# A change to a kernel

A Trainium2 kernel in Tile. Each change is traced through the code before it is run; then its result is given, and at the end why.

## The inputs

From the reference program:

~~~python
kernel_name = 'mk_gnn_resnorm_d4_gnn_r16_2a0c18'
~~~

The reference program's inputs, by name, type and shape:

~~~text
x: float32 [6250, 128]
src: int32 [100000]
dst: int32 [100000]
edge_attr_16: float32 [100000, 16]
edge_type_8: int32 [100000]
edge_weight: float32 [100000]
L0_gnn_W: float32 [128, 128]
L0_gnn_edge_w: float32 [16, 128]
L0_gnn_b: float32 [128]
L1_gnn_weight: float32 [8, 128, 128]
L1_gnn_bias: float32 [128]
L2_gnn_mlp_w1: float32 [256, 64]
L2_gnn_mlp_b1: float32 [64]
L2_gnn_mlp_w2: float32 [64, 1]
L2_gnn_mlp_b2: float32 [1]
L2_gnn_conv_w: float32 [128, 128]
L2_gnn_conv_b: float32 [128]
L3_gnn_W1: float32 [4, 128, 128]
L3_gnn_b1: float32 [4, 128]
L3_gnn_W2: float32 [4, 128, 128]
L3_gnn_b2: float32 [4, 128]
~~~

## The kernel

This version passes the check below. Parts that the changes do not touch are left out, as marked.

~~~python
from contextlib import ExitStack
import concourse.bass as bass
import concourse.tile as tile
from concourse import mybir
from concourse.masks import make_identity
from concourse._compat import with_exitstack
F32 = mybir.dt.float32
F16 = mybir.dt.float16
F8 = mybir.dt.float8e4
I32 = mybir.dt.int32
AF = mybir.ActivationFunctionType
ALU = mybir.AluOpType
AX = mybir.AxisListType
PSUM = bass.MemoryType.PSUM
DRAM = bass.MemoryType.DRAM
P = 128
N = 6250
E = 100000
D = 128
NREL = 8
HID = 64
NLAY = 4
ADIM = 16
EPS = 1e-5
NC = (E + P - 1) // P
NCP = 784
NB = 13
NPAD = NB * 512
NROW = (N + P - 1) // P * P
STEP = 8
BACK = 60
WIN = 128
NBLK = (N + P - 1) // P
NBP = 56
SB = 256
NSB = (N + SB - 1) // SB
MARG = 8
G8 = 6
CPS = SB // STEP
SLOT_MAX = 15
# ... lines 41 to 46 stand in the diff
    return min(4, (N - 512 * b + P - 1) // P)
@with_exitstack
def gnn_kernel(ctx: ExitStack, tc: tile.TileContext, I, out):
    nc = tc.nc
    const = ctx.enter_context(tc.tile_pool(name="const", bufs=1))
    res = ctx.enter_context(tc.tile_pool(name="res", bufs=1))
    dr = ctx.enter_context(tc.tile_pool(name="dr", bufs=1, space=DRAM))
    wk = ps = None
    def pool_(name, bufs=1):
        return tc.tile_pool(name=name, bufs=bufs, reuse_waits="tile")
    def psum_(name):
        return tc.tile_pool(name=name, bufs=2, space=PSUM, reuse_waits="tile")
    def dtile(shape, dt, name):
        return dr.tile(shape, dt, name=name)
    src_i = const.tile([P, NCP], I32, name="src_i")
    nc.scalar.dma_start(src_i, I["src"])
    def load(name, shape, ap, eng=None):
        t = const.tile(shape, F32, name=name)
# ... lines 65 to 70 left out
    w0 = load("w0", [P, D], I["L0_gnn_W"])
    ident = const.tile([P, P], F32, name="ident")
    make_identity(nc, ident)
    iota = const.tile([P, P], F32, name="iota")
    nc.gpsimd.iota(iota, pattern=[[1, P]], base=0, channel_multiplier=0,
                   allow_small_or_imprecise_dtypes=True)
    pid = const.tile([P, 3], F32, name="pid")
    for k, base in enumerate((0, 1, P + 1)):
        nc.gpsimd.iota(pid[:, k:k + 1], pattern=[[0, 1]], base=base, channel_multiplier=1,
                       allow_small_or_imprecise_dtypes=True)
    zlhs = const.tile([P, P], F16, name="zlhs")
    nc.vector.memset(zlhs, 0.0)
    zrhs = const.tile([P, 512], F16, name="zrhs")
    nc.vector.memset(zrhs, 0.0)
    ones = const.tile([P, P], F32, name="ones")
    nc.vector.memset(ones, 1.0)
    T0 = dtile([NROW, D], F32, "T0")
    T1 = dtile([NROW * NREL, D], F32, "T1")
    XD = dtile([NPAD, D], F32, "XD")
    TXT = dtile([NPAD, D], F32, "TXT")
# ... lines 91 to 96 stand in the diff
        return t[512 * b:512 * b + P * n, :].rearrange("(k p) w -> p k w", p=P)
    def table0(b):
        n = nblocks(b)
        xt = wk.tile([P, 512], F32, name="xt", tag="xt", bufs=3)
        nc.sync.dma_start(xt, I["xT"][:, 512 * b:512 * (b + 1)])
        pm = ps.tile([P, 4, D], F32, name="pm", tag="n")
        for k in range(n):
            nc.tensor.matmul(pm[:, k, :], xt[:, P * k:P * (k + 1)], w0, start=True, stop=True)
        o = wk.tile([P, 4, D], F32, name="o0", tag="y")
        nc.scalar.copy(o[:, :n], pm[:, :n])
# ... lines 107 to 119 left out
    def rsqrt(r, v, t):
# ... lines 121 to 124 left out
        nc.vector.tensor_scalar(t, t, -0.5, 1.5, op0=ALU.mult, op1=ALU.add)
        nc.vector.tensor_mul(r, r, t)
    def layernorm(o, y, n):
        st = wk.tile([P, 4, 6], F32, name="st")
        mv = wk.tile([P, 4, 2], F32, name="mv")
        for k in range(n):
            nc.vector.bn_stats(st[:, k, :], y[:, k, :])
        for k in range(n):
            nc.vector.bn_aggr(mv[:, k, :], st[:, k, :])
        ve = wk.tile([P, 4], F32, name="ve")
        nc.vector.tensor_scalar(ve[:, :n], mv[:, :n, 1], EPS, None, op0=ALU.add)
        r = wk.tile([P, 4], F32, name="r")
        t = wk.tile([P, 4], F32, name="t")
        rsqrt(r[:, :n], ve[:, :n], t[:, :n])
        for k in range(n):
            nc.vector.tensor_scalar(o[:, k, :], y[:, k, :], mv[:, k, 0:1], r[:, k:k + 1],
                                    op0=ALU.subtract, op1=ALU.mult)
    def res_norm(o, b, pT, x, func, bias):
        n = nblocks(b)
        sT = wk.tile([P, 512], F32, name="sT", tag="sT")
        nc.scalar.activation(sT, pT, func, bias=bias, scale=1.0)
# ... lines 146 to 148 left out
        layernorm(o, y, n)
    def cols_of(x, n):
        pt = to_cols(x, n)
        xt = wk.tile([P, 4, D], F32, name="xc", tag="sT")
        nc.scalar.copy(xt[:, :n], pt[:, :n])
        return xt
    def residual(table):
        ahead = {}
        def get(b):
            for k in (b, b + 1):
                if k < NB and k not in ahead:
                    ahead[k] = wk.tile([P, 4, D], F32, name="xr")
                    n = nblocks(k)
                    nc.scalar.dma_start(ahead[k][:, :n], rows(table, k, D))
            return ahead[b]
        return get
    def table1(b, x):
        n = nblocks(b)
        xt = cols_of(x, n)
        for k in range(n):
            o = wk.tile([P, NREL, D], F32, name="o1")
            for h in range(2):
# ... lines 171 to 174 left out
                else:
                    nc.scalar.copy(o[:, 4 * h:4 * h + 4, :], pm)
            r0 = (512 * b + P * k) * NREL
            nc.sync.dma_start(T1[r0:r0 + P * NREL, :].rearrange("(p r) w -> p r w", r=NREL), o)
    def split(o, y, scale):
        nc.scalar.activation(o[0], y, AF.Copy, scale=scale)
        nc.vector.scalar_tensor_tensor(o[1], y, scale, o[0], op0=ALU.mult, op1=ALU.subtract)
    def node0(get):
        def f(b, pT):
# ... lines 184 to 186 left out
            nc.sync.dma_start(rows(XD, b, D), o[:, :n])
            table1(b, o)
        return f
    def node1(get):
        def f(b, pT):
            n = nblocks(b)
            o = wk.tile([P, 4, D], F32, name="xo")
            res_norm(o, b, pT, get(b), AF.Relu, b1)
            nc.sync.dma_start(rows(XD, b, D), o[:, :n])
# ... lines 196 to 198 left out
            for k in range(n):
# ... lines 200 to 202 left out
                nc.scalar.copy(ot[:, k, :], pm[:, 2 * HID:2 * HID + D])
            split([AB[:, 4 * b:4 * b + n, h, :] for h in range(2)], ab[:, :n], sab[:, 0:1])
            nc.sync.dma_start(rows(TXT, b, D), ot[:, :n])
        return f
    def gather(t, table, idx):
        nc.gpsimd.indirect_dma_start(out=t, out_offset=None, in_=table,
                                     in_offset=bass.IndirectOffsetOnAxis(ap=idx, axis=0))
    touch = {}
    for c in range(NC):
# ... lines 212 to 214 left out
    def windows():
        acc = {}
        def scatter(c, lhsT, oh):
            w = STEP * c - BACK
            for b in [b for b in touch if c in (touch[b][0], touch[b][-1]) or touch[b][0] < c < touch[b][-1]]:
                if c == touch[b][0]:
                    acc[b] = ps.tile([P, 512], F32, name="acc", tag="acc")
                    nc.tensor.matmul(acc[b], zlhs, zrhs, start=True, stop=False, skip_group_check=True)
                lo, hi = max(w, 512 * b), min(w + WIN, 512 * (b + 1))
# ... lines 224 to 227 left out
    def onehot(c, weight=None):
        oh = wk.tile([P, WIN], F32, name="oh", bufs=8)
# ... lines 230 to 236 left out
    def pass0(node, gp, bg):
        sc = windows()
        for g in range(NCP // 8):
# ... lines 240 to 242 left out
            for j in range(2):
# ... lines 244 to 247 left out
                G = gp.tile([P, 4, D], F32, name="G")
# ... lines 249 to 257 left out
    def pass1(node, gp, bg):
        sc = windows()
        for c0 in range(0, NC, 4):
            bg(c0)
            cs = range(c0, min(c0 + 4, NC))
            G = gp.tile([P, 4, D], F32, name="G")
# ... lines 264 to 268 left out
    def sort(pool):
        for J in range(NSB):
            c0 = CPS * J - MARG
            k0, k1 = max(0, -c0), min(8 * G8, NCP - c0)
# ... lines 273 to 318 left out
            for g in range(ng):
                os_ = pool.tile([P, P, 8], F16, name="os", bufs=3)
                nc.vector.tensor_tensor(os_, iow[:, :P, :], sl8[:, g, None, :].to_broadcast([P, P, 8]), op=ALU.is_equal)
# ... lines 322 to 325 left out
            nc.scalar.copy(sdl[:, J, :, :NBLK], put[:, :2 * NBLK].rearrange("p (h w) -> p h w", h=2))
            yield
            pt = ps.tile([NBLK, 2, P], F32, name="ptr", tag="bg")
            for h in range(2):
                nc.tensor.matmul(pt[:, h, :], sdl[:, J, h, :NBLK], ident16, start=True, stop=True)
            sr = pool.tile([NBLK, 2, P], F16, name="sr", bufs=2)
            nc.scalar.copy(sr, pt)
            nc.sync.dma_start(SD[J].rearrange("h i s -> i h s"), sr)
            yield
    def build(pool):
        for J in range(NSB):
            ct = pool.tile([P, NBLK, SB], F8, name="ct", bufs=2)
            od = OD[P * J:P * (J + 1), :]
            tot = ps.tile([P, 512], F32, name="tot", tag="bga", bufs=1)
            nc.tensor.matmul(tot, zlhs, zrhs, start=True, stop=False, skip_group_check=True)
            for i0 in range(0, NBLK, 8):
                n = min(8, NBLK - i0)
                oh_s = pool.tile([P, P, 8], F16, name="oh_s", bufs=2)
                oh_d = pool.tile([P, SB * 8], F8, name="oh_d", bufs=3)[:, :SB * n].rearrange("p (w c) -> p w c", c=n)
                nc.vector.tensor_tensor(oh_s[:, :, :n], iow[:, :P, :n],
                                        sdl[:, J, 0, None, i0:i0 + n].to_broadcast([P, P, n]), op=ALU.is_equal)
                yield
                nc.vector.tensor_tensor(oh_d, iow[:, :, :n], sdl[:, J, 1, None, i0:i0 + n].to_broadcast([P, SB, n]),
                                        op=ALU.is_equal, saturate=False)
                nc.sync.dma_start(od[:, SB * i0:SB * (i0 + n)], oh_d.rearrange("p w c -> p (w c)"))
                yield
                for c0 in range(0, n, 2):
                    m = min(2, n - c0)
                    pc = ps.tile([P, 2, SB], F32, name="pc", tag="bg")
                    for h in range(m):
                        i = i0 + c0 + h
                        own = 0 <= i - 2 * J < 2
                        nc.tensor.matmul(pc[:, h, :], oh_s[:, :, c0 + h], oh_d[:, :, c0 + h], start=True, stop=not own)
                        if own:
                            nc.tensor.matmul(pc[:, h, P * (i - 2 * J):P * (i - 2 * J + 1)], ident16, ident16,
                                             start=False, stop=True)
                        nc.tensor.matmul(tot[:, i:i + 1], oh_s[:, :, c0 + h], ones16[:, :1], start=False, stop=False,
                                         skip_group_check=True)
                        nc.tensor.matmul(tot[:1, P:P + SB], ones16[:, :1], oh_d[:, :, c0 + h], start=False,
                                         stop=(i == NBLK - 1), skip_group_check=True)
                    nc.scalar.activation(ct[:, i0 + c0:i0 + c0 + m, :], pc[:, :m], AF.Copy, saturate=False)
                    yield
            nc.sync.dma_start(CD[P * J:P * (J + 1), :], ct.rearrange("p i w -> p (i w)"))
            nc.vector.tensor_tensor(seen[:, 0, :], seen[:, 0, :], tot[:, :NBLK], op=ALU.add)
            nc.vector.tensor_tensor(seen[:, 1, :], seen[:, 1, :], tot[:, :NBLK], op=ALU.max)
            md = pool.tile([1, 1], F32, name="md")
            nc.vector.tensor_reduce(md, tot[:1, P:P + SB], AX.X, ALU.max)
            nc.vector.tensor_tensor(stat[:, 0:1], stat[:, 0:1], md, op=ALU.max)
            yield
    def paced(gen, steps, total):
        done = 0
        def bg(c):
            nonlocal done
            while done < steps * c // total:
                done += 1
                next(gen, None)
        return bg
    def pow2(sc, u):
        nc.vector.tensor_scalar(u, u, 1.01, 2.0 ** -100, op0=ALU.mult, op1=ALU.max)
        e = wk.tile([1, 2], I32, name="se")
        nc.vector.tensor_scalar(e[:, 1:2], u.bitcast(I32), 0x7F800000, None, op0=ALU.bitwise_and)
        nc.vector.tensor_scalar(e[:, 0:1], e[:, 1:2], -1.0, float(0x7F000000), op0=ALU.mult, op1=ALU.add)
        s = wk.tile([1, 2], F32, name="sf")
        nc.vector.tensor_scalar(s[:, 0:1], e[:, 0:1].bitcast(F32), 2.0 ** 14, None, op0=ALU.mult)
        nc.vector.tensor_scalar(s[:, 1:2], e[:, 1:2].bitcast(F32), 2.0 ** -14, None, op0=ALU.mult)
        pb = ps.tile([P, 512], F32, name="psc", tag="n")
        nc.tensor.matmul(pb[:, :2], ones[:1, :], s, start=True, stop=True)
        nc.vector.tensor_copy(sc, pb[:, :2])
    def max_to_one(o, t):
        m = wk.tile([P, 1], F32, name="mx")
        nc.vector.tensor_reduce(m, t, AX.X, ALU.max)
        pt = ps.tile([P, P], F32, name="pmx", tag="n")
        nc.tensor.transpose(pt[:1, :], m, ident)
        nc.vector.tensor_reduce(o, pt[:1, :], AX.X, ALU.max)
    def scales2():
        aw = wk.tile([P, 2 * HID + D], F32, name="aw", tag="sT")
        nc.scalar.activation(aw, w2cat, AF.Abs)
        am = wk.tile([1, 2 * HID], F32, name="am")
        nc.scalar.activation(am, mb1[:1], AF.Abs)
# ... lines 405 to 407 left out
        nc.vector.scalar_tensor_tensor(u, pc[:1, :2 * HID], LNMAX, am, op0=ALU.mult, op1=ALU.add)
        v = wk.tile([1, 2], F32, name="v2")
        nc.vector.tensor_reduce(v[:, 0:1], u, AX.X, ALU.max)
        nc.vector.tensor_reduce(v[:, 1:2], pc[:1, 2 * HID:2 * HID + D], AX.X, ALU.max)
        nc.vector.tensor_scalar(v[:, 1:2], v[:, 1:2], LNMAX, None, op0=ALU.mult)
        pow2(sab, v[:, 0:1])
        pow2(sxt, v[:, 1:2])
    def bounds3():
        aw1 = wk.tile([P, NLAY, D], F32, name="aw1", tag="sT")
        aw2 = wk.tile([P, NLAY, D], F32, name="aw2", tag="y")
        ab1 = wk.tile([P, NLAY], F32, name="ab1")
        ab2 = wk.tile([1, NLAY, D], F32, name="ab2", tag="sT")
        nc.scalar.activation(aw1, w31, AF.Abs)
        nc.scalar.activation(aw2, w32, AF.Abs)
        nc.scalar.activation(ab1, b31, AF.Abs)
        nc.scalar.activation(ab2, b32r[:1], AF.Abs)
        pc = ps.tile([P, 512], F32, name="pbc", tag="n")
        for l in range(NLAY):
            nc.tensor.matmul(pc[:, l:l + 1], aw1[:, l, :], ones[:, :1], start=True, stop=True)
        cs = wk.tile([P, NLAY], F32, name="cs1")
        nc.vector.tensor_copy(cs, pc[:, :NLAY])
        pa = ps.tile([P, 4, D], F32, name="pba", tag="n")
        for l in range(NLAY):
            nc.tensor.matmul(pa[:1, l, :], cs[:, l:l + 1], aw2[:, l, :], start=True, stop=True)
        nc.vector.tensor_reduce(ca, pa[:1], AX.X, ALU.max)
        pb = ps.tile([P, 4, D], F32, name="pbb", tag="n")
        for l in range(NLAY):
            nc.tensor.matmul(pb[:1, l, :], ab1[:, l:l + 1], aw2[:, l, :], start=True, stop=True)
# ... lines 436 to 442 stand in the diff
        else:
            max_to_one(u, big)
        nc.vector.scalar_tensor_tensor(u, stat[:, 0:1], 1.0, u, op0=ALU.add, op1=ALU.mult)
        nc.vector.tensor_mul(u, u, ca[:, l:l + 1])
        nc.vector.tensor_add(u, u, cbx[:, l:l + 1])
        pow2(sc, u)
    def halves(pool, J, h, name, pids):
        bc = pool.tile([P, len(h), NBLK * P], F16, name="bc", bufs=2)
        a = SD[J]
        nc.sync.dma_start(bc, bass.AP(tensor=a.tensor, offset=a.offset, ap=[[0, P], [1, len(h) * NBLK * P]]))
        for i0, i1 in ((0, 24), (24, NBLK)):
            ts = []
            for k, (hk, q) in enumerate(pids):
                t = pool.tile([P, 25, P], F16, name=f"{name}{k}", bufs=2)
                nc.vector.tensor_scalar(t[:, :i1 - i0].rearrange("p i s -> p (i s)"), bc[:, hk, P * i0:P * i1],
                                        pid[:, q:q + 1], None, op0=ALU.is_equal)
                ts.append(t)
            yield i0, i1, ts
    def edge_weights(pool):
        dg = [ps.tile([16, 13, 2, 16], F32, name=f"dg{k}", tag=f"dg{k}", bufs=1) for k in range(2)]
        for J in range(NSB):
            for i0, i1, (st, o0, o1) in halves(pool, J, (0, 1), "oh", ((0, 1), (1, 1), (1, 2))):
                for g0 in range(i0, i1, 8):
                    n = min(8, i1 - g0)
                    ph = ps.tile([P, 8, HID], F32, name="ph", tag="h", bufs=4)
                    for k in range(n):
                        i = g0 + k
                        parts = [(st, i, 0), (o0, 2 * J, HID)] + ([(o1, 2 * J + 1, HID)] if 2 * J + 1 < NBLK else [])
                        for q, (t, blk, f) in enumerate(parts):
                            for h in range(2):
                                nc.tensor.matmul(ph[:, k, :], t[:, i - i0, :], AB[:, blk, h, f:f + HID],
                                                 start=(q == 0 and h == 0), stop=(q == len(parts) - 1 and h == 1))
                    g = wk.tile([P, 8, HID], F32, name="ge")
# ... lines 476 to 482 stand in the diff
        for k, (j0, j1) in enumerate(((0, 13), (13, NSB))):
            nc.vector.tensor_reduce(dw[:, j0:j1, :], dg[k][:, :j1 - j0].rearrange("p j h l -> p j l h"), AX.X, ALU.add)
        nc.sync.dma_start(DEG[0].rearrange("(j h l) -> h j l", h=16, l=16), dw)
        dgr = pool.tile([NBLK, P], F32, name="dgr")
        nc.sync.dma_start(dgr, DEG[0, :NBLK * P].rearrange("(i p) -> i p", p=P))
        nc.vector.tensor_scalar(dgr, dgr, 1.0, None, op0=ALU.add)
        dr_, dt = pool.tile([NBLK, P], F32, name="dr_"), pool.tile([NBLK, P], F32, name="dt")
        rsqrt(dr_, dgr, dt)
        pt = ps.tile([P, 512], F32, name="pdt", tag="n")
        nc.tensor.transpose(pt[:, :NBLK], dr_, ident[:NBLK, :NBLK])
        for h in range(2):
            nc.vector.tensor_scalar(dinv[:, h, :], pt[:, :NBLK], sxt[:, h:h + 1], None, op0=ALU.mult)
    def degrees(pool, dg, J0):
        nc.scalar.activation(ew[:, J0:J0 + ZB, :], zed[:, J0:J0 + ZB, :], AF.Sigmoid, bias=mb2, scale=1.0)
        e2 = pool.tile([P, 2, ZB, NBP], F16, name="e2")
        split([e2[:, h] for h in range(2)], ew[:, J0:J0 + ZB, :], 1.0)
        def each(t):
            return t.rearrange("p (g c) -> p g c", c=8)[:, :, None, :].to_broadcast([P, NBP // 8, 16, 8])
        tab = iow[:, None, :16, :].to_broadcast([P, NBP // 8, 16, 8])
        for J in range(J0, J0 + ZB):
            dh = pool.tile([P, NBP // 8, 16, 8], F16, name="dh", bufs=2)
            nc.vector.tensor_tensor(dh, tab, each(dpart[:, 0, J, :]), op=ALU.is_equal)
            dl = pool.tile([P, 3, NBP // 8, 16, 8], F16, name="dl", bufs=2)
            nc.vector.tensor_tensor(dl[:, 2], tab, each(dpart[:, 1, J, :]), op=ALU.is_equal)
# ... lines 507 to 511 left out
    def messages(pool):
        tx = pool.tile([P, NBLK, 2, D], F16, name="tx")
        get, getx = residual(TXT), residual(XD)
        late = []
        def prepare(i):
            xr = get(i // 4)
            split([tx[:, i, h, :] for h in range(2)], xr[:, i % 4, :], dinv[:, 0, i:i + 1])
        def later():
            while late:
                late.pop(0)()
        def scatter(acc, od, i0, n, gs, w, first):
            def f():
                for k in range(n):
                    i = i0 + k
                    g, c = i // 8, i % 8
                    m = min(8, NBLK - 8 * g)
                    oh = od[:, SB * 8 * g:SB * (8 * g + m)].rearrange("p (w c) -> p w c", c=m)[:, :w, c]
                    for h in range(2):
                        nc.tensor.matmul(acc[:, :w], gs[:, h, k, :], oh, start=(first and k == 0 and h == 0), stop=False)
            return f
        def finish(J, acc, w):
            def f():
                kb = w // P
                for k in range(kb):
                    for h in range(2):
                        nc.tensor.matmul(acc[:, P * k:P * (k + 1)], tx[:, 2 * J + k, h, :], ident16, start=False,
                                         stop=(k == kb - 1 and h == 1))
                sT = wk.tile([P, SB], F32, name="s2")
                nc.scalar.copy(sT[:, :w], acc[:, :w])
                pt = to_rows(sT, kb)
                y = wk.tile([P, 2, D], F32, name="y2")
                for k in range(kb):
                    nc.vector.scalar_tensor_tensor(y[:, k, :], pt[:, k, :], dinv[:, 1, 2 * J + k:2 * J + k + 1], cb,
                                                   op0=ALU.mult, op1=ALU.add)
                xr = getx(J // 2)
                k0 = 2 * (J % 2)
                nc.vector.tensor_add(y[:, :kb], y[:, :kb], xr[:, k0:k0 + kb])
                o = wk.tile([P, 4, D], F32, name="xo")
# ... lines 550 to 555 stand in the diff
        for J in range(NSB):
            w = min(SB, NROW - SB * J)
            od = pool.tile([P, ODW], F8, name="od", bufs=2)
            nc.sync.dma_start(od, OD[P * J:P * (J + 1), :])
            acc = ps.tile([P, 512], F32, name="acc2", tag="acc")
            for i0, i1, (st,) in halves(pool, J, (0,), "os", ((0, 1),)):
                for g0 in range(i0, i1, 4):
                    n = min(4, i1 - g0)
                    if J == 0:
                        for i in range(g0 + 4, min(g0 + 8, NBLK)):
                            prepare(i)
                    pg = ps.tile([P, 4, D], F32, name="pg", tag="g", bufs=4)
                    for k in range(n):
# ... lines 569 to 624 stand in the diff
        zero = big.tile([P, 512], F32, name="zero")
        nc.vector.memset(zero, 0.0)
        X = [big.tile([P, 4, D], F32, name=f"X{b}") for b in range(NB)]
        XT_ = [big.tile([P, 4, D], F32, name=f"Xt{b}") for b in range(NB)]
        HT = [big.tile([P, 512], F32, name=f"Ht{b}") for b in range(NB)]
        ewt = big.tile([P, NCP], F32, name="ewt")
        degc = big.tile([P, 4 * NB], F32, name="degc")
        dv = big.tile([P, 4 * NB], F32, name="dv")
        dt = big.tile([P, 4 * NB], F32, name="dvt")
        TA = dtile([NROW, HID], F32, "TA")
        TB = dtile([NROW, HID], F32, "TB")
        TX = dtile([NROW, D], F32, "TX")
        T3 = [dtile([NROW, D], F32, f"T3_{i}") for i in range(2)]
        ACC = dtile([NPAD + P, D], F32, "ACC")
        dst_i = big.tile([P, NCP], I32, name="dst_i")
        nc.sync.dma_start(dst_i, I["dst"])
        dstf = big.tile([P, NCP], F32, name="dstf")
        nc.vector.tensor_copy(dstf, dst_i)
        di2 = big.tile([P, NCP], I32, name="di2")
        nc.vector.tensor_scalar(di2, dstf, 0.0, None, op0=ALU.max)
        lower = big.tile([P, P], F32, name="lower")
        nc.vector.tensor_scalar(lower, iota, pid[:, 0:1], None, op0=ALU.is_lt)
        trash = big.tile([P, 1], F32, name="trash")
        nc.vector.tensor_scalar(trash, pid[:, 0:1], float(TRASH), None, op0=ALU.add)
# ... lines 649 to 656 left out
        def add(i, msg):
            dc = pick(wk.tile([P, 1], F32, name="g_dc"), dstf[:, bass.ds(i, 1)], F32)
            pd = ps.tile([P, P], F32, name="g_pd", tag="n")
            nc.tensor.transpose(pd, dc.to_broadcast([P, P]), ident)
            M = wk.tile([P, P], F32, name="g_M")
            nc.vector.tensor_scalar(M, pd, dc, None, op0=ALU.is_equal)
# ... lines 663 to 667 left out
            nc.vector.tensor_reduce(f[:, 0:1], q, AX.X, ALU.add)
            nc.vector.tensor_scalar(f[:, 1:2], f[:, 0:1], 0.0, None, op0=ALU.is_equal)
            nc.vector.scalar_tensor_tensor(f[:, 1:2], dc, 0.0, f[:, 1:2], op0=ALU.is_ge, op1=ALU.mult)
# ... lines 671 to 675 left out
            gather(A, ACC, di)
# ... lines 677 to 680 left out
        def gath(i, table, idx, w=D):
            ix = pick(wk.tile([P, 1], I32, name="g_ix"), idx[:, bass.ds(i, 1)], I32)
            G = wk.tile([P, w], F32, name=f"g_G{w}")
            gather(G, table, ix)
            return G
        def finish(node):
            for b in range(NB):
                ar = wk.tile([P, 4, D], F32, name="g_ar")
                nc.sync.dma_start(ar, ACC[512 * b:512 * (b + 1), :].rearrange("(k p) w -> p k w", p=P))
                pT = ps.tile([P, 512], F32, name="g_pT", tag="acc")
                for k in range(4):
                    nc.tensor.transpose(pT[:, P * k:P * (k + 1)], ar[:, k, :], ident)
                node(b, pT)
        def weighted(i, G, wt):
            m = wk.tile([P, D], F32, name="g_m")
            wc = pick(wk.tile([P, 1], F32, name="g_wc"), wt[:, bass.ds(i, 1)], F32)
            nc.vector.tensor_scalar(m, G, wc, None, op0=ALU.mult)
            return m
        def g_node0(b, pT):
            res_norm(X[b], b, pT, X[b], AF.Identity, b0)
            table1(b, X[b])
        def g_node1(b, pT):
            res_norm(X[b], b, pT, X[b], AF.Relu, b1)
            n = nblocks(b)
            xt = cols_of(X[b], n)
            ab = wk.tile([P, 4, D], F32, name="ab")
            for k in range(n):
# ... lines 708 to 710 left out
                nc.scalar.copy(XT_[b][:, k, :], pm[:, 2 * HID:2 * HID + D])
            nc.sync.dma_start(rows(TA, b, HID), ab[:, :n, :HID])
            nc.sync.dma_start(rows(TB, b, HID), ab[:, :n, HID:])
        def g_deg(b, a):
            n = nblocks(b)
            r = wk.tile([1, 512], F32, name="g_row")
            nc.scalar.copy(r, a[:1, :])
# ... lines 718 to 720 left out
            nc.vector.tensor_scalar(degc[:, 4 * b:4 * b + n], pd[:, :n], 1.0, None, op0=ALU.add)
        def g_node2(b, pT):
            n = nblocks(b)
            sT = wk.tile([P, 512], F32, name="sT", tag="sT")
            nc.scalar.copy(sT, pT)
# ... lines 726 to 729 left out
            for k in range(n):
                nc.vector.scalar_tensor_tensor(y[:, k, :], t[:, k, :], dv[:, 4 * b + k:4 * b + k + 1], cb,
                                               op0=ALU.mult, op1=ALU.add)
            nc.vector.tensor_add(y[:, :n], y[:, :n], X[b][:, :n])
            layernorm(X[b], y, n)
            nc.sync.dma_start(rows(T3[0], b, D), X[b][:, :n])
            pt2 = to_cols(X[b], n)
            nc.scalar.copy(HT[b][:, :P * n], pt2[:, :n].rearrange("p k w -> p (k w)"))
        def g_node3(l):
            def f(b, pT):
                n = nblocks(b)
                w = P * n
                hT = wk.tile([P, 512], F32, name="hT", tag="sT")
                nc.vector.tensor_add(hT[:, :w], pT[:, :w], HT[b][:, :w])
                p1 = ps.tile([P, 512], F32, name="p1", tag="n")
                nc.tensor.matmul(p1[:, :w], w31[:, l, :], hT[:, :w], start=True, stop=True)
                yT = wk.tile([P, 512], F32, name="yT")
                nc.scalar.activation(yT[:, :w], p1[:, :w], AF.Relu, bias=b31[:, l:l + 1], scale=1.0)
                p2 = ps.tile([P, 4, D], F32, name="p2", tag="n")
# ... lines 749 to 751 left out
                for k in range(n):
                    nc.vector.tensor_add(y[:, k, :], p2[:, k, :], b32r[:, l, :])
                if l < NLAY - 1:
                    nc.sync.dma_start(rows(T3[(l + 1) % 2], b, D), y[:, :n])
                    p3 = ps.tile([P, 512], F32, name="p3", tag="n")
                    nc.tensor.matmul(p3[:, :w], w32[:, l, :], yT[:, :w], start=True, stop=True)
                    nc.scalar.activation(HT[b][:, :w], p3[:, :w], AF.Identity, bias=b32[:, l:l + 1], scale=1.0)
                else:
                    nc.vector.tensor_add(y[:, :n], y[:, :n], X[b][:, :n])
                    o = wk.tile([P, 4, D], F32, name="of", tag="xo")
                    layernorm(o, y, n)
                    for k in range(n):
                        r0 = 512 * b + P * k
                        m = min(P, N - r0)
                        nc.sync.dma_start(out[r0:r0 + m, :], o[:m, k, :])
            return f
        for b in range(NB):
            nc.scalar.dma_start(X[b], I["x"][512 * b:512 * (b + 1), :].rearrange("(k p) w -> p k w", p=P))
        clear()
        with tc.For_i(0, NCP // 8, 1) as g:
            at = wk.tile([P, P], F32, name="g_at")
            nc.sync.dma_start(at, I["attr"][:, bass.ds(g * P, P)])
            for j in range(2):
                pe = ps.tile([P, 4, D], F32, name="g_pe", tag="e", bufs=1)
                edge_ew(at, pe, j)
                for k in range(4):
                    i = g * 8 + (4 * j + k)
                    G = gath(i, T0, src_i)
                    m = wk.tile([P, D], F32, name="g_m")
                    nc.vector.tensor_mul(m, G, pe[:, k, :])
                    add(i, m)
        finish(g_node0)
        clear()
        with tc.For_i(0, NCP, 1) as i:
            add(i, weighted(i, gath(i, T1, idx1), norm))
        finish(g_node1)
        clear()
        with tc.For_i(0, NCP, 1) as i:
            ga = gath(i, TA, src_i, HID)
            ix = pick(wk.tile([P, 1], I32, name="g_ix2"), di2[:, bass.ds(i, 1)], I32)
            gb = wk.tile([P, HID], F32, name="g_gb")
            gather(gb, TB, ix)
# ... lines 794 to 800 left out
            nc.vector.tensor_reduce(z, q, AX.X, ALU.add)
            w = wk.tile([P, 1], F32, name="g_w")
            nc.scalar.activation(w, z, AF.Sigmoid, bias=mb2, scale=1.0)
            nc.vector.tensor_copy(ewt[:, bass.ds(i, 1)], w)
            m = wk.tile([P, D], F32, name="g_m")
            nc.vector.tensor_scalar(m, ones, w, None, op0=ALU.mult)
            add(i, m)
        finish(g_deg)
        rsqrt(dv[:, :NBLK], degc[:, :NBLK], dt[:, :NBLK])
        for b in range(NB):
            n = nblocks(b)
            for k in range(n):
                nc.vector.tensor_scalar(XT_[b][:, k, :], XT_[b][:, k, :], dv[:, 4 * b + k:4 * b + k + 1], None,
                                        op0=ALU.mult)
            nc.sync.dma_start(rows(TX, b, D), XT_[b][:, :n])
        clear()
        with tc.For_i(0, NCP, 1) as i:
            add(i, weighted(i, gath(i, TX, src_i), ewt))
        finish(g_node2)
        for l in range(NLAY):
            clear()
            with tc.For_i(0, NCP, 1) as i:
                add(i, gath(i, T3[l % 2], src_i))
            finish(g_node3(l))
    phase0 = ExitStack()
    ps = phase0.enter_context(psum_("ps0"))
    gp = phase0.enter_context(pool_("gp", 4))
    wk = phase0.enter_context(pool_("w0", 2))
    for b in range(NB):
        table0(b)
    norm = const.tile([P, NCP], F32, name="norm")
    nc.scalar.dma_start(norm, I["nrm"])
    rel = const.tile([P, NCP], F32, name="rel")
    idx1 = const.tile([P, NCP], I32, name="idx1")
    rel16 = const.tile([P, NCP], F16, name="rel16")
    hi16 = const.tile([P, NCP], F16, name="hi16")
    lo16 = const.tile([P, NCP], F16, name="lo16")
    cnt = const.tile([P, 1], F32, name="cnt")
    with pool_("chk") as ck:
# ... lines 840 to 844 left out
        nc.gpsimd.iota(wbase, pattern=[[STEP, NCP]], base=-BACK, channel_multiplier=0,
                       allow_small_or_imprecise_dtypes=True)
        nc.vector.tensor_sub(rel, dst_i, wbase)
        nc.vector.scalar_tensor_tensor(idx1, src_i, float(NREL), typ_i, op0=ALU.mult, op1=ALU.add)
        nc.vector.tensor_copy(rel16, rel)
        part = ck.tile([P, NCP], I32, name="part")
        nc.vector.tensor_scalar(part, src_i, 7, None, op0=ALU.arith_shift_right)
        nc.vector.tensor_scalar(hi16, part, 1.0, None, op0=ALU.add)
        part2 = ck.tile([P, NCP], I32, name="part2")
        nc.vector.tensor_scalar(part2, src_i, P - 1, None, op0=ALU.bitwise_and)
        nc.vector.tensor_scalar(lo16, part2, 1.0, None, op0=ALU.add)
        inw = ck.tile([P, NCP], F32, name="inw")
        in2 = ck.tile([P, NCP], F32, name="in2")
        nc.vector.tensor_scalar(inw, rel, 0.0, None, op0=ALU.is_ge)
        nc.vector.scalar_tensor_tensor(in2, rel, float(WIN - 1), inw, op0=ALU.is_le, op1=ALU.mult)
        nc.vector.tensor_reduce(cnt, in2, AX.X, ALU.add)
    iow = const.tile([P, SB, 8], F16, name="iow")
    nc.gpsimd.iota(iow, pattern=[[1, SB], [0, 8]], base=1, channel_multiplier=0,
                   allow_small_or_imprecise_dtypes=True)
    ramp = const.tile([P, 8 * G8], F16, name="ramp")
    nc.gpsimd.iota(ramp, pattern=[[STEP, 8 * G8]], base=1 - BACK - STEP * MARG, channel_multiplier=0,
# ... lines 866 to 871 stand in the diff
    nc.vector.tensor_scalar(tri, iota, pid[:, 0:1], None, op0=ALU.is_ge)
    late = const.tile([P, 2 * 8 * G8], F16, name="late")
    nc.vector.memset(late[:, :8 * G8], 0.0)
    nc.vector.memset(late[:, 8 * G8:], 1.0)
    ewm = const.tile([P, 8, D], F32, name="ewm")
    nc.vector.memset(ewm, 0.0)
    for g in range(8):
        nc.sync.dma_start(ewm[ADIM * g:ADIM * (g + 1), g, :], I["L0_gnn_edge_w"])
    b0 = column("b0", I["L0_gnn_b"])
    w1r = load("w1r", [P, NREL, D], I["L1_gnn_weight"].rearrange("r i o -> i r o"))
    b1 = column("b1", I["L1_gnn_bias"])
    w2cat = const.tile([P, 2 * HID + D], F32, name="w2cat")
# ... lines 884 to 886 left out
    mb1 = const.tile([P, 2 * HID], F32, name="mb1")
# ... lines 888 to 890 left out
    mw2 = const.tile([P, 8, HID], F32, name="mw2")
# ... lines 892 to 895 left out
    w31 = load("w31", [P, NLAY, D], I["L3_gnn_W1"].rearrange("l i o -> i l o"))
    w32 = load("w32", [P, NLAY, D], I["L3_gnn_W2"].rearrange("l i o -> i l o"))
    b31 = const.tile([P, NLAY], F32, name="b31")
    b32 = const.tile([P, NLAY], F32, name="b32")
    b32r = const.tile([P, NLAY, D], F32, name="b32r")
    a1, a2 = I["L3_gnn_b1"], I["L3_gnn_b2"]
    with nc.allow_non_contiguous_dma(reason="biases as columns"):
        for l in range(NLAY):
            nc.sync.dma_start(b31[:, l:l + 1], bass.AP(tensor=a1.tensor, offset=a1.offset + l * D, ap=[[1, P], [1, 1]]))
            nc.sync.dma_start(b32[:, l:l + 1], bass.AP(tensor=a2.tensor, offset=a2.offset + l * D, ap=[[1, P], [1, 1]]))
    nc.sync.dma_start(b32r, bass.AP(tensor=a2.tensor, offset=a2.offset, ap=[[0, P], [D, NLAY], [1, D]]))
    sdl = res.tile([P, NSB, 2, NBP], F16, name="sdl")
    nc.vector.memset(sdl, 0.0)
    zed = res.tile([P, NSB, NBP], F32, name="zed")
    nc.vector.memset(zed, 0.0)
    ew = res.tile([P, NSB, NBP], F32, name="ew")
    dpart = res.tile([P, 2, NSB, NBP], F16, name="dpart")
    dinv = res.tile([P, 2, NBLK], F32, name="dinv")
    seen = res.tile([P, 2, NBLK], F32, name="seen")
    nc.vector.memset(seen, 0.0)
    stat = res.tile([1, 8], F32, name="stat")
# ... lines 917 to 924 stand in the diff
    with pool_("sort") as pool:
        gen = sort(pool)
        pass0(node0(residual(I["x"])), gp, paced(gen, 630, NC))
        for _ in gen:
            pass
    phase0.close()
    abp = ExitStack()
    AB = abp.enter_context(pool_("ab")).tile([P, NBLK, 2, D], F16, name="AB")
    with psum_("ps1") as ps, pool_("gp1", 4) as gp, pool_("w1", 2) as wk, pool_("build") as pool:
        scales2()
        gen = build(pool)
        pass1(node1(residual(XD)), gp, paced(gen, 950, NC))
        for _ in gen:
            pass
        bounds3()
        fin = wk.tile([P, 2], F32, name="fin", bufs=1)
        nc.vector.tensor_reduce(fin[:, 0:1], seen[:, 0, :], AX.X, ALU.add)
# ... lines 942 to 944 left out
        nc.vector.tensor_reduce(stat[:, 1:2], cps[:1, :2], AX.X, ALU.min)
# ... lines 946 to 949 left out
        di = pool.tile([P, NSB, NBP], I32, name="di")
        nc.vector.tensor_scalar(di, sdl[:, :, 1, :], -1.0, None, op0=ALU.add)
        dq = pool.tile([P, NSB, NBP], I32, name="dq")
        nc.vector.tensor_scalar(dq, di, 4, None, op0=ALU.arith_shift_right)
        nc.vector.tensor_scalar(dpart[:, 0], dq, 1.0, None, op0=ALU.add)
        nc.vector.tensor_scalar(dq, di, 15, None, op0=ALU.bitwise_and)
        nc.vector.tensor_scalar(dpart[:, 1], dq, 1.0, None, op0=ALU.add)
    with psum_("ps2") as ps, pool_("w2", 2) as wk, pool_("two") as pool:
        edge_weights(pool)
    abp.close()
    with pool_("xp0") as xpool:
        XP = xpool.tile([P, NBLK, 2, D], F16, name="xp0")
# ... lines 962 to 973 stand in the diff
                tc.tile_pool(name="gen", bufs=2) as pool:
            general(pool, bp)
_WEIGHTS = ["L0_gnn_W", "L0_gnn_edge_w", "L0_gnn_b", "L1_gnn_weight", "L1_gnn_bias", "L2_gnn_mlp_w1", "L2_gnn_mlp_b1",
            "L2_gnn_mlp_w2", "L2_gnn_mlp_b2", "L2_gnn_conv_w", "L2_gnn_conv_b", "L3_gnn_W1", "L3_gnn_b1", "L3_gnn_W2",
            "L3_gnn_b2"]
def kernel(**inputs):
    import numpy as np
    import concourse.bacc as bacc
    from concourse.bass_utils import run_bass_kernel_spmd as run
# ... lines 983 to 988 left out
    x[:N] = a["x"]
# ... lines 990 to 992 left out
    arrays = {
        "src": by_chunk(a["src"], 0), "dst": by_chunk(a["dst"], -1), "typ": by_chunk(a["edge_type_8"], 0),
# ... lines 995 to 1000 left out
    I = {k: nc.dram_tensor(f"in_{k}_dram", v.shape, mybir.dt.from_np(v.dtype), kind="ExternalInput").ap()
         for k, v in arrays.items()}
    out = nc.dram_tensor("out_0_dram", (N, D), F32, kind="ExternalOutput").ap()
# ... lines 1004 to 1007 left out
~~~

## The check

Each version is built for the chip and then run in the instruction-level simulator with its race detector on. The run must end, and the outputs must be finite and agree with the reference within bounds. A version can fail by a data race, a semaphore race, a deadlock, NaN or inf, wrong values, a read of memory that it has not written, or a refusal by the build. The simulator fills memory that was never written with NaN and refuses most reads of bytes that still belong to an earlier tile. Tile gives a tile its slot at its first write; tiles of one tag take their slots in the order in which the code first writes them, while other ready work may be reordered; a deadlock over slots is found when the kernel is built. The race detector takes semaphore waits and drains, with what follows from them, as order. Queue order serves between TensorE's matmuls and transposes, except in the row-tile case below; on another engine it does not order a compute instruction's write after an earlier compute instruction's read, whatever the distance. It also counts as data races, when nothing orders them, two engines on one PSUM bank and 32-partition quadrant, reads included; two matmuls from different row tiles of one tiling mode into one bank and quadrant; and two Pool instructions in which different Q7 cores both read or both write the same 16 partitions, the cores being counted from each operand's start partition. A wait on an engine's compute instruction covers its earlier compute instructions. Most reads of SBUF or PSUM bytes last written under another tensor's name are refused, padding included.

## Change 1, to the kernel above

~~~diff
--- before.py
+++ after.py
@@ -41,6 +41,10 @@
 ODW = NBLK * SB
 LNMAX = 1.01 * (D - 1) ** 0.5
 S0 = 2.0 ** 11
+PN0 = 4608
+DEFER = 5
+GLAG = 12
+ZACT = 4
 ZB = 5
 TRASH = NPAD
 def nblocks(b):
@@ -91,6 +95,7 @@
     CD = dtile([NSB * P, ODW], F8, "CD")
     OD = dtile([NSB * P, ODW], F8, "OD")
     SD = dtile([NSB, 2, NBLK, P], F16, "SD")
+    TP = [dtile([NROW, 2 * D], F16, f"TP{k}") for k in range(2)]
     DEG = dtile([1, NSB * SB], F32, "DEG")
     def rows(t, b, w):
         n = nblocks(b)
@@ -436,7 +441,7 @@
         t = wk.tile([1, NLAY, D], F32, name="tb", tag="y")
         nc.vector.tensor_add(t, pb[:1], ab2)
         nc.vector.tensor_reduce(cbx, t, AX.X, ALU.max)
-    def scale3(l, sc):
+    def scale3(l, sc, big):
         u = wk.tile([1, 1], F32, name="su")
         if l == 0:
             nc.vector.memset(u, LNMAX)
@@ -476,7 +481,11 @@
                     nc.scalar.activation(g[:, :n], ph[:, :n], AF.Gelu, scale=sab[:, 1:2])
                     q = wk.tile([P, 8, HID], F32, name="gq")
                     nc.gpsimd.tensor_mul(q[:, :n], g[:, :n], mw2[:, :n])
-                    nc.vector.tensor_reduce(zed[:, J, g0:g0 + n], q[:, :n], AX.X, ALU.add)
+                    na = min(n, ZACT)
+                    for k in range(na):
+                        nc.scalar.activation(g[:, k, :], q[:, k, :], AF.Copy, accum_out=zed[:, J, g0 + k:g0 + k + 1])
+                    if n > na:
+                        nc.vector.tensor_reduce(zed[:, J, g0 + na:g0 + n], q[:, na:n], AX.X, ALU.add)
             if J % ZB == ZB - 1:
                 degrees(pool, dg, J - ZB + 1)
         dw = pool.tile([16, NSB, 16], F32, name="dw")
@@ -550,6 +559,7 @@
                 layernorm(o, y, kb)
                 nc.sync.dma_start(XD[SB * J:SB * J + w, :].rearrange("(k p) w -> p k w", p=P), o[:, :kb])
                 split([XP[:, 2 * J:2 * J + kb, h, :] for h in range(2)], o[:, :kb], S0)
+                nc.sync.dma_start(rows3(0, J, kb), XP[:, 2 * J:2 * J + kb])
             return f
         for i in range(4):
             prepare(i)
@@ -569,56 +579,131 @@
                         for h in range(2):
                             nc.tensor.matmul(pg[:, k, :], st[:, g0 + k - i0, :], tx[:, g0 + k, h, :],
                                              start=(h == 0), stop=(h == 1))
+                    gw = wk.tile([P, 4, D], F32, name="gw", bufs=3)
+                    nc.vector.tensor_tensor(gw[:, :n], pg[:, :n], ew[:, J, g0:g0 + n, None].to_broadcast([P, n, D]),
+                                            op=ALU.mult)
                     gs = pool.tile([P, 2, 4, D], F16, name="gs", bufs=4)
-                    for k in range(n):
-                        i = g0 + k
-                        split([gs[:, h, k, :] for h in range(2)], pg[:, k, :], ew[:, J, i:i + 1])
+                    nc.scalar.copy(gs[:, 0, :n], gw[:, :n])
+                    nc.gpsimd.tensor_sub(gs[:, 1, :n], gw[:, :n], gs[:, 0, :n])
                     later()
                     late.append(scatter(acc, od, g0, n, gs, w, g0 == 0))
             late.append(finish(J, acc, w))
         later()
-    def dense_layer(l, xp, xn, sc, scn, pool):
-        if l < NLAY - 1:
-            scale3(l, scn)
-        getx = residual(XD)
-        for J in range(NSB):
-            w = min(SB, NROW - SB * J)
+    def rows3(l, J, kb):
+        return TP[l % 2][SB * J:SB * J + P * kb, :].rearrange("(k p) (h w) -> p k h w", p=P, h=2)
+    def last_stage(pool, XN):
+        xp = [XP, XN]
+        tasks = []
+        step = 0
+        bigs = [wk.tile([P, NSB], F32, name=f"big{k}", bufs=1) for k in range(2)]
+        scl = [wk.tile([P, 2], F32, name=f"scl{k}", bufs=1) for k in range(2)]
+        nc.vector.memset(scl[0][:, 0:1], S0)
+        nc.vector.memset(scl[0][:, 1:2], 1.0 / S0)
+        dense = [(J, min(SB, PN0 - SB * J)) for j, J in enumerate(range((PN0 + SB - 1) // SB))]
+        chunks = [c for c in range(NC) if STEP * c - BACK + WIN > PN0]
+        nsteps = len(dense) * NBLK
+        def tick():
+            nonlocal step
+            step += 1
+            while tasks and tasks[0][0] <= step:
+                tasks.pop(0)[1]()
+        def after(n, f):
+            tasks.append((step + n, f))
+        def node(l, n0, w, acc, getx):
             kb = w // P
-            ct = pool.tile([P, NBLK, SB], F8, name="cd")
-            src = CD[P * J:P * (J + 1), :].rearrange("p (i w) -> p i w", w=SB)
-            for q in range(4):
-                i0, i1 = NBLK * q // 4, NBLK * (q + 1) // 4
-                nc.sync.dma_start(ct[:, i0:i1, :], src[:, i0:i1, :])
-            ph = ps.tile([P, 512], F32, name="ph", tag="acc")
-            for i in range(NBLK):
-                for h in range(2):
-                    nc.tensor.matmul(ph[:, :w], xp[:, i, h, :], ct[:, i, :w], start=(i == 0 and h == 0),
-                                     stop=(i == NBLK - 1 and h == 1))
-            hT = wk.tile([P, SB], F32, name="hT")
-            nc.scalar.activation(hT[:, :w], ph[:, :w], AF.Copy, scale=sc[:, 1:2])
-            p1 = ps.tile([P, 512], F32, name="p1", tag="m")
-            nc.tensor.matmul(p1[:, :w], w31[:, l, :], hT[:, :w], start=True, stop=True)
-            yT = wk.tile([P, SB], F32, name="yT")
-            nc.scalar.activation(yT[:, :w], p1[:, :w], AF.Relu, bias=b31[:, l:l + 1], scale=1.0)
-            p2 = ps.tile([P, 4, D], F32, name="p2", tag="n")
-            for k in range(kb):
-                nc.tensor.matmul(p2[:, k, :], yT[:, P * k:P * (k + 1)], w32[:, l, :], start=True, stop=True)
-            y = wk.tile([P, 2, D], F32, name="y3")
-            nc.vector.tensor_add(y[:, :kb], p2[:, :kb], b32r[:, l:l + 1, :].to_broadcast([P, kb, D]))
-            if l < NLAY - 1:
-                split([xn[:, 2 * J:2 * J + kb, h, :] for h in range(2)], y[:, :kb], scn[:, 0:1])
-                ay = wk.tile([P, SB], F32, name="ay")
-                nc.scalar.activation(ay[:, :w], y[:, :kb].rearrange("p k w -> p (k w)"), AF.Abs)
-                nc.vector.tensor_reduce(big[:, J:J + 1], ay[:, :w], AX.X, ALU.max)
-            else:
-                xr, k0 = getx(J // 2), 2 * (J % 2)
-                nc.vector.tensor_add(y[:, :kb], y[:, :kb], xr[:, k0:k0 + kb])
-                o = wk.tile([P, 4, D], F32, name="of")
-                layernorm(o, y, kb)
+            blk = n0 // P
+            hT = wk.tile([P, SB], F32, name="hT", bufs=3)
+            nc.scalar.activation(hT[:, :w], acc[:, :w], AF.Copy, scale=scl[l % 2][:, 1:2])
+            def first():
+                p1 = ps.tile([P, 512], F32, name="p1", tag="m")
+                nc.tensor.matmul(p1[:, :w], w31[:, l, :], hT[:, :w], start=True, stop=True)
+                yT = wk.tile([P, SB], F32, name="yT")
+                nc.scalar.activation(yT[:, :w], p1[:, :w], AF.Relu, bias=b31[:, l:l + 1], scale=1.0)
+                after(DEFER, lambda: second(yT))
+            def second(yT):
+                p2 = ps.tile([P, 4, D], F32, name="p2", tag="n")
                 for k in range(kb):
-                    r0 = SB * J + P * k
-                    m = min(P, N - r0)
-                    nc.sync.dma_start(out[r0:r0 + m, :], o[:m, k, :])
+                    nc.tensor.matmul(p2[:, k, :], yT[:, P * k:P * (k + 1)], w32[:, l, :], start=True, stop=True)
+                y = wk.tile([P, 2, D], F32, name="y3")
+                nc.vector.tensor_add(y[:, :kb], p2[:, :kb], b32r[:, l:l + 1, :].to_broadcast([P, kb, D]))
+                if l < NLAY - 1:
+                    xn = xp[(l + 1) % 2][:, blk:blk + kb]
+                    split([xn[:, :, h, :] for h in range(2)], y[:, :kb], scl[(l + 1) % 2][:, 0:1])
+                    nc.sync.dma_start(TP[(l + 1) % 2][n0:n0 + w, :].rearrange("(k p) (h w) -> p k h w", p=P, h=2), xn)
+                    ay = wk.tile([P, SB], F32, name="ay")
+                    nc.scalar.activation(ay[:, :w], y[:, :kb].rearrange("p k w -> p (k w)"), AF.Abs)
+                    nc.vector.tensor_reduce(bigs[l % 2][:, n0 // SB:n0 // SB + 1], ay[:, :w], AX.X, ALU.max)
+                else:
+                    xr, k0 = getx(n0 // 512), blk % 4
+                    nc.vector.tensor_add(y[:, :kb], y[:, :kb], xr[:, k0:k0 + kb])
+                    o = wk.tile([P, 4, D], F32, name="of")
+                    layernorm(o, y, kb)
+                    for k in range(kb):
+                        r0 = n0 + P * k
+                        m = min(P, N - r0)
+                        nc.sync.dma_start(out[r0:r0 + m, :], o[:m, k, :])
+            after(DEFER, first)
+        for l in range(NLAY):
+            xl = xp[l % 2]
+            getx = residual(XD)
+            ahead, accs = [], {}
+            queue = list(chunks)
+            def fetch():
+                if queue:
+                    c = queue.pop(0)
+                    G = wk.tile([P, 2, D], F16, name="G3", bufs=10)
+                    gather(G.rearrange("p h w -> p (h w)"), TP[l % 2], src_i[:, c:c + 1])
+                    ahead.append((c, G))
+            def one_chunk():
+                c, G = ahead.pop(0)
+                oh = wk.tile([P, WIN], F16, name="oh3", bufs=4)
+                nc.vector.tensor_scalar(oh, iota16, rel[:, c:c + 1], None, op0=ALU.is_equal)
+                w0 = STEP * c - BACK
+                for n0 in range(max(w0, PN0) // SB * SB, min(w0 + WIN, NROW), SB):
+                    na, nb = max(n0, PN0), min(n0 + SB, NROW)
+                    if n0 not in accs:
+                        accs[n0] = ps.tile([P, 512], F32, name="acg", tag="acg")
+                        nc.tensor.matmul(accs[n0][:, :SB], zlhs, zrhs[:, :SB], start=True, stop=False,
+                                         skip_group_check=True)
+                    lo, hi = max(w0, na), min(w0 + WIN, nb)
+                    for h in range(2):
+                        nc.tensor.matmul(accs[n0][:, lo - na:hi - na], G[:, h, :], oh[:, lo - w0:hi - w0],
+                                         start=False, stop=False, skip_group_check=True)
+                for n0 in sorted(accs):
+                    na, nb = max(n0, PN0), min(n0 + SB, NROW)
+                    if not ahead and not queue or w0 + STEP >= nb:
+                        for k in range((nb - na) // P):
+                            for h in range(2):
+                                nc.tensor.matmul(accs[n0][:, P * k:P * (k + 1)], xl[:, na // P + k, h, :], ident16,
+                                                 start=False, stop=(k == (nb - na) // P - 1 and h == 1),
+                                                 skip_group_check=True)
+                        node(l, na, nb - na, accs.pop(n0), getx)
+                fetch()
+            for _ in range(8):
+                fetch()
+            done = 0
+            for j, (J, w) in enumerate(dense):
+                ct = pool.tile([P, NBLK, SB], F8, name="cd")
+                src = CD[P * J:P * (J + 1), :].rearrange("p (i w) -> p i w", w=SB)
+                for q in range(4):
+                    i0, i1 = NBLK * q // 4, NBLK * (q + 1) // 4
+                    nc.sync.dma_start(ct[:, i0:i1, :], src[:, i0:i1, :])
+                ph = ps.tile([P, 512], F32, name="ph", tag="acc")
+                for i in range(NBLK):
+                    for h in range(2):
+                        nc.tensor.matmul(ph[:, :w], xl[:, i, h, :], ct[:, i, :w], start=(i == 0 and h == 0),
+                                         stop=(i == NBLK - 1 and h == 1))
+                    tick()
+                    if j == 0 and i == 2 * DEFER + 8 and l < NLAY - 1:
+                        scale3(l, scl[(l + 1) % 2], bigs[(l + 1) % 2])
+                    m = j * NBLK + i + 1
+                    while done < len(chunks) * (m - GLAG) // (nsteps - GLAG):
+                        one_chunk()
+                        done += 1
+                node(l, SB * J, w, ph, getx)
+        while tasks:
+            step += 1
+            tick()
     def general(pool, big):
         nonlocal wk
         wk = pool
@@ -866,6 +951,8 @@
                    allow_small_or_imprecise_dtypes=True)
     ident16 = const.tile([P, P], F16, name="ident16")
     nc.vector.tensor_copy(ident16, ident)
+    iota16 = const.tile([P, P], F16, name="iota16")
+    nc.vector.tensor_copy(iota16, iota)
     ones16 = const.tile([P, P], F16, name="ones16")
     nc.vector.memset(ones16, 1.0)
     tri = const.tile([P, P], F16, name="tri")
@@ -917,8 +1004,6 @@
     nc.vector.memset(stat, 0.0)
     ca = res.tile([1, NLAY], F32, name="ca")
     cbx = res.tile([1, NLAY], F32, name="cbx")
-    big = res.tile([P, NSB], F32, name="big")
-    scl = [res.tile([P, 2], F32, name=f"scl{i}") for i in range(2)]
     sab = res.tile([P, 2], F32, name="sab")
     sxt = res.tile([P, 2], F32, name="sxt")
     bad = res.tile([1, 1], I32, name="bad")
@@ -962,12 +1047,7 @@
         with psum_("ps3") as ps, pool_("w3", 2) as wk, pool_("three") as pool:
             messages(pool)
         with psum_("ps4") as ps, pool_("w4", 2) as wk, pool_("xp1") as xpool2, pool_("cd", 3) as pool:
-            nc.vector.memset(scl[0][:, 0:1], S0)
-            nc.vector.memset(scl[0][:, 1:2], 1.0 / S0)
-            XN = xpool2.tile([P, NBLK, 2, D], F16, name="xp1")
-            for l in range(NLAY):
-                dense_layer(l, XP, XN, scl[l % 2], scl[(l + 1) % 2], pool)
-                XP, XN = XN, XP
+            last_stage(pool, xpool2.tile([P, NBLK, 2, D], F16, name="xp1"))
     flag = nc.values_load(bad, min_val=0, max_val=1)
     with tc.If(flag > 0):
         with tc.tile_pool(name="psg", bufs=2, space=PSUM) as ps, tc.tile_pool(name="big", bufs=1) as bp, \
~~~

### Trace

**Step 1. The hunks in order.**
- Constants PN0=4608, DEFER=5, GLAG=12, ZACT=4.
- `TP`: two DRAM tables of [6272, 256] F16.
- `scale3` takes `big` as an argument.
- `edge_weights`: up to 4 row sums move to ScalarE `accum_out`; `g` is overwritten.
- `finish` in `messages` also stores XP to `TP[0]`.
- `messages`: the product goes through `gw` (F32, 3 slots), then ScalarE and Pool make the halves.
- `dense_layer` becomes `last_stage`: dense columns for nodes below 4608, gathers above, node work deferred by `after`. PSUM tags are acc, acg, m, n; new in `wk` are G3, oh3, bigs, scl, and hT gets `bufs=3`.
- `iota16` is added; `big` and `scl` leave `res`; the call site changes.

**Step 2. Row sums.** `nc.scalar.activation(g[:, k, :], q[:, k, :], AF.Copy, accum_out=zed[...])` overwrites `g` after Pool's `tensor_mul` read it. Both are tile accesses, so the write-after-read is tracked. `zed` was set to zero, so adding or overwriting gives the same sum. For J's last group g0=48, n=1: na=1 and the vector reduce is skipped by `if n > na`. Sound.

**Step 3. Messages.** `gw` reads one PSUM tensor `pg` and an SBUF broadcast of `ew`, which is legal on VectorE. Pool's `tensor_sub` has only SBUF operands, as the Trainium skill's PSUM page demands. `scatter` still reads `gs[:, h, k, :]`, and both halves are filled for `:n`. For J=24, w=128 and kb=1: `rows3` gives rows 6144..6271, shape [128,1,2,128], matching the XP slice. All 6272 rows of `TP[0]` are written by the end of `messages`. `rows3` is defined before `messages` is called.

**Step 4. Ranges of the last stage.** `dense`: J=0..17, w=256. `chunks`: 8c+68 > 4608 gives c=568..781, 214 chunks. nsteps=18·49=882. First chunk: w0=4484, n0=4608, columns lo=4608 to hi=4612. A middle one, c=615: w0=4860, n0=4608 and 4864; w0+8=4868 ≥ 4864 closes 4608. Last, c=781: w0=6188, n0=6144, hi=6272; `not ahead and not queue` closes it. At most two `acg` tiles are open, with two slots. The zero matmul starts the bank, and the later ones use start=False. The self term is added through `ident16`, as the diagonal of CD does for dense columns. Arithmetic agrees.

**Step 5. PSUM space.** acc, acg, m, n at two each make 8 banks; `pmx` and `psc` use tag n. It fits exactly.

**Step 6. Are `bigs` and `scl` filled before being read?** Columns 0..17 come from dense nodes and 18..24 from sparse ones. `scale3` runs at i=18, after 19 ticks of the new layer; the last node's `second` runs at tick 10. So all 25 columns are written. The scale is first used at step 59 of its layer. This closes on `i == 2 * DEFER + 8`.

**Step 7. Can the two-slot `xr` lock up?** In layer 3, dense and sparse nodes share `getx`. Code order of first writes is 0,1,2,9,10,3,4,5,11,6,7,12,8. Tile 3 waits for tile 9, last read near step 348, before tile 3's use at 353. Tile 8 waits for tile 11, read last by node 5888 near step 868, though J=16 wants tile 8 at step 843. Node 5888's add needs only its own `y3` slot, the second one, and not J=16's result; it may be scheduled ahead, after which tile 8 loads. No cycle appears.

**Step 8. Do the gathers of a new layer follow the writes of the table?** The table is written in `second`: `nc.sync.dma_start(TP[(l + 1) % 2][n0:n0 + w, :]..., xn)`. `second` is reached by `after(DEFER, first)` and then `after(DEFER, lambda: second(yT))`, thus ten ticks after `node`.

End of layer 0: at m=882, 214·870//870=214, so the last chunk is handled after tick 882. Its `node(0, 6144, 128, ...)` queues `first` for step 887. Then `node(l, SB * J, w, ph, getx)` for J=17 (rows 4352..4607) also queues step 887. The loop goes to l=1 with both tasks pending: `while tasks:` stands after the whole `for l` loop, so it does not drain them here.

**Step 9. What l=1 issues first.** `for _ in range(8): fetch()` comes before any `tick()`. Each call traces `gather(..., TP[l % 2], src_i[:, c:c + 1])` on `TP[1]` for c=568..575. At that point rows 4352..4607 and 6144..6271 of `TP[1]` have never been written by anyone; their stores are traced only at step 892. Tile derives dependencies from traced accesses, so the gathers wait for the 23 earlier blocks' stores, and the two late stores become writes after a read. They are ordered, so this is no race, but in the wrong order.

GLAG=12 does delay `one_chunk`: 214·(m−12)//870 first reaches 1 at m=17, past tick 10. The fetches made there are therefore safe, while the first eight are not covered by it.

**Step 10. Does an index fall there?** Eight chunks hold 1024 source indices. The missing rows hold 256 + 106 real nodes of 6250, nearly 6%, so about 59 hits for sources spread over the nodes. The draw of `src` is not printed; avoiding all those rows would need an unusual graph. The blocks of layer 0 are in `TP[0]`, so `TP[1]` holds no older finite copy.

**Step 11. Consequence.** The unwritten DRAM rows hold NaN. The gather carries them into G3, and the matmul with `oh` multiplies them: even a zero one-hot entry times NaN is NaN, so entire accumulator columns of n0=4608 become NaN. `hT`, `y` and the output follow. In layers 2 and 3 the same prefetch would return stale rows of two layers earlier.

**Step 12. Weighing.** The row sums, the halves, PSUM space, scales and `xr` slots hold up. The eight early gathers are in the code order itself, so every schedule meets them. The forecast is that non-finite values appear at the start of layer 1, originating in a read of unwritten rows of `TP[1]`; that read could also be reported as such, but the gather merely copies NaN, and the arithmetic after it shows NaN. Stale values come later and rank below.

Verdict before the run: it produces NaN or inf (chance of passing: 4 in 100).

### Result

The version produced NaN or inf.

~~~text
NonfiniteError: TP1_92 has 1280 nan elements, 3.90625% of the runs that the gather moves
~~~

## Trying a fix

Steps 8 to 10 found it. `TP1_92` is the `TP[1]` table; its 1280 NaN elements are 5 of one gather's 128 rows, at 256 elements each. Prefetch must follow the deferred stores at tick 10; placing it after tick 11 preserves the overlap across layers.

~~~diff
--- before.py
+++ after.py
@@ -680,6 +680,4 @@
                         node(l, na, nb - na, accs.pop(n0), getx)
                 fetch()
-            for _ in range(8):
-                fetch()
             done = 0
             for j, (J, w) in enumerate(dense):
@@ -695,4 +693,7 @@
                                          stop=(i == NBLK - 1 and h == 1))
                     tick()
+                    if j == 0 and i == 2 * DEFER:
+                        for _ in range(8):
+                            fetch()
                     if j == 0 and i == 2 * DEFER + 8 and l < NLAY - 1:
                         scale3(l, scl[(l + 1) % 2], bigs[(l + 1) % 2])
~~~

At `i == 10`, eleven ticks have passed, so both late stores precede the first gather in code order in every layer. The first `one_chunk` comes at m=17 and finds eight chunks in `ahead`. No tile is added, and first writes within each tag keep their order, so space and slots stand. The remaining risk is a fault in layers 1 to 3 that the NaN stop hid, such as wrong values. Chance of passing: 88 in 100.

The patched version passed the check.

The pass confirms that the first eight gathers of a layer must come after the queued stores; the patched version was not run on a chip. The patch cures the fault and leaves `after` in place. The eight gathers now stand behind the first eleven ticks in layer 0 too, where no store is queued. Draining `tasks` before the next layer's fetches would also do, at the cost of the deferral across layers.

## Why change 1 failed

Dependencies follow traced order: a gather waits only for stores that stand before it in the code, and a store traced later is made to wait for the gather. That rule is one of Tile's tracking. Before the change, `dense_layer` traced all of a layer's node work before the next layer began, and it read `xp` in SBUF with no gather. A chip would be harmed too: its gathers would fetch whatever DRAM held, and stale rows in layers 2 and 3.

The trace in hindsight. Steps 8 and 9 decided it, and their counts hold on recount: 214 chunks, `first` due at step 887, the stores at 892, 23 earlier blocks.

Step 12 is false in "the gather merely copies NaN, and the arithmetic after it shows NaN": the message is raised on the rows that the gather moves, so the spread through the matmul in step 11 was never reached.

Step 10 rested on the unprinted draw of `src`; the message settles that indices do fall on unwritten rows. Step 7 leaned on the scheduler's freedom; the patched version keeps the shared `getx` and passes, so there is no deadlock over slots there. No second fault showed.

To carry over. When a change defers stores through a task queue, check that every read that needs their data comes after them in code order, across a layer boundary too; dependency tracking cannot make a read wait for a store not yet traced.
